# A change to a kernel

A Trainium2 kernel in Tile. Each change is traced through the code before it is run; then its result is given, and at the end why.

## The inputs

The reference program's inputs, by name, type and shape:

~~~text
x: float32 [3125, 256]
src: int32 [103125]
dst: int32 [103125]
L0_gnn_W_rel: float32 [256, 512]
L0_gnn_b_rel: float32 [512]
L0_gnn_W_root: float32 [256, 512]
L0_gnn_W_ih: float32 [2048, 512]
L0_gnn_W_hh: float32 [2048, 512]
L0_gnn_b_ih: float32 [2048]
L0_gnn_b_hh: float32 [2048]
L0_gnn_W_fc: float32 [512, 256]
L0_gnn_b_fc: float32 [256]
L0_mix_kln_weight: float32 [8, 1, 32]
L0_mix_kln_bias: float32 [8, 1, 32]
L0_mix_vln_weight: float32 [8, 1, 32]
L0_mix_vln_bias: float32 [8, 1, 32]
L0_ffn_Wr: float32 [256, 8]
L0_ffn_br: float32 [8]
L0_ffn_ln_g: float32 [8, 256]
L0_ffn_ln_b: float32 [8, 256]
L0_ffn_W1: float32 [8, 256, 1024]
L0_ffn_b1: float32 [8, 1024]
L0_ffn_W2: float32 [8, 1024, 256]
L0_ffn_b2: float32 [8, 256]
~~~

## The kernel

This version passes the check below. Parts that the changes do not touch are left out, as marked.

~~~python
from contextlib import ExitStack
import concourse.bass as bass
import concourse.tile as tile
from concourse import mybir
from concourse.bass import ds
from concourse.masks import make_identity
from concourse._compat import with_exitstack
F32 = mybir.dt.float32
I32 = mybir.dt.int32
BF16 = mybir.dt.bfloat16
F32R = mybir.dt.float32r
AF = mybir.ActivationFunctionType
OP = mybir.AluOpType
AX = mybir.AxisListType
N = 3125
C = 256
P = 126
T = 25
LAST = N - (T - 1) * P
NP = T * P
TQ = 4
KC = C // 128
HEADS = 8
HC = C // HEADS
DH = 512
KH = DH // 128
NE = 8
HID = 1024
KF = HID // 128
LN_EPS = 1e-5
MIX_EPS = 1e-5
D = 6
NG = NP // D
GQ = 5
GP = NG // GQ
SB = 256
NX = N // SB + 1
NBLK = 2 * N // SB + NE
SURE = 2 * N // SB + NE // 2
R = -(-N // SB) * SB
ROW = C + NE + 1
XROWS = NE * R + SB
KS = 2 * KC + KF
G = 8
GE = 256
GH = GE // 128
DT = D * T
BANK = 3
AC = 252
TB = 5
FAR = 1 << 20
MAGIC = 12582912.0
NONE = 3e38
@with_exitstack
def gps_layer(
    ctx: ExitStack,
    tc: tile.TileContext,
    n_edges: int,
    x, src, dst,
    W_rel, b_rel, W_root, W_ihT, b_ih, b_hh, W_fc, b_fc,
    kln_w, kln_b, vln_w, vln_b,
    Wr, br, ln_g, ln_b, W1, b1, W2, b2,
    out,
):
    nc = tc.nc
    NCP = src.shape[1]
    ROWS = -(-(NP + 128) // 128) * 128
    const = ctx.enter_context(tc.tile_pool(name="const", bufs=1))
    main = ctx.enter_context(tc.tile_pool(name="main", bufs=1))
    gw = ctx.enter_context(tc.tile_pool(name="gw", bufs=1))
    stat = ctx.enter_context(tc.tile_pool(name="stat", bufs=4))
    psum = ctx.enter_context(tc.tile_pool(name="psum", bufs=1, space=bass.MemoryType.PSUM))
    dram = ctx.enter_context(tc.tile_pool(name="dram", bufs=1, space=bass.MemoryType.DRAM))
    def ps_tr():
        return psum.tile([128, 512], F32, tag="tr", name="ps_tr", bufs=2)
    def ps_mm():
        return psum.tile([128, 512], F32, tag="mm", name="ps_mm", bufs=3)
    def ps_o():
        return psum.tile([128, 512], F32, tag="o", name="ps_o", bufs=3)
    def rows_of(vec, n, parts):
        return bass.AP(tensor=vec.tensor, offset=vec.offset, ap=[[0, parts], [1, n]])
    xn_dram = dram.tile([NP, C], F32, name="xn_dram")
    xT_dram = dram.tile([128, KC, NP], F32, name="xT_dram")
    root_dram = dram.tile([128, KH, NP], F32, name="root_dram")
    agg_dram = dram.tile([ROWS, C], F32, name="agg_dram")
    xs_dram = dram.tile([XROWS, ROW], F32, name="xs_dram")
    acc_dram = dram.tile([N + 128, C], F32, name="acc_dram")
    ends_dram = dram.tile([NCP + GH, 128, 2], F32, name="ends_dram")
    def tiles_of(ap, t0, t1):
        return ap[t0 * P:t1 * P, :].rearrange("(t p) c -> p t c", p=P)
    def load_nodes(to, t0, t1):
        if t1 == T:
            nc.vector.memset(to[:, T - 1 - t0, :], 0.0)
            nc.sync.dma_start(to[:LAST, T - 1 - t0, :], x[(T - 1) * P:N, :])
            t1 = T - 1
        if t1 > t0:
            nc.sync.dma_start(to[:, :t1 - t0, :], tiles_of(x, t0, t1))
    aggT = main.tile([128, KC, NP], F32, name="aggT")
    edges = ExitStack()
    ep = edges.enter_context(tc.tile_pool(name="edges", bufs=1))
    rowT = ep.tile([128, NG, GH], BF16, name="rowT")
    keyT = ep.tile([128, NG, GH], BF16, name="keyT")
    hi = ep.tile([P, T, C], F32R, name="hi")
    lo = ep.tile([P, T, C], F32R, name="lo")
    two = ep.tile([128, 1, DT, GH], BF16, name="two")
    jp = edges.enter_context(tc.tile_pool(name="adj", bufs=2))
    A0 = jp.tile([P, T, AC], F32R, name="A0", bufs=1)
    nodes = ExitStack()
    np_ = nodes.enter_context(tc.tile_pool(name="nodes", bufs=1))
    xn = np_.tile([P, T, C], F32, name="xn")
    found = ExitStack()
    sp = found.enter_context(tc.tile_pool(name="find", bufs=1, side="right"))
    raw = sp.tile([128, 2, NCP], I32, name="raw")
    firsts = sp.tile([GP, NCP], I32, name="firsts")
    behind = sp.tile([128, NCP], I32, name="behind")
    nc.vector.memset(behind[96:, :], FAR)
    wroot = gw.tile([128, KC, DH], F32, name="wroot")
    nc.sync.dma_start(raw[:, 0, :], dst)
    nc.sync.dma_start(raw[:, 1, :], src)
    nc.sync.dma_start(firsts, dst[0:1, :].to_broadcast([GP, NCP]))
    for b in range(T // TB):
        load_nodes(xn[:, b * TB:(b + 1) * TB, :], b * TB, (b + 1) * TB)
        if b == 1:
            nc.sync.dma_start(wroot, W_root.rearrange("(k p) m -> p k m", p=128))
    nc.sync.dma_start(behind[:112, :], dst[1:113, :])
    nc.sync.dma_start(behind[111:127, :], dst[112:, :])
    nc.sync.dma_start(behind[127:, :NCP - 1], dst[0:1, 1:])
    ident = const.tile([128, 128], F32, name="ident")
    make_identity(nc, ident)
    cols = const.tile([128, 128], F32, name="cols")
    nc.gpsimd.iota(cols, pattern=[[1, 128]], base=0, channel_multiplier=0,
                   allow_small_or_imprecise_dtypes=True)
    part = const.tile([128, 1], F32, name="part")
    nc.gpsimd.iota(part, pattern=[[0, 1]], base=0, channel_multiplier=1,
                   allow_small_or_imprecise_dtypes=True)
    limit = sp.tile([GP, GQ], F32, name="limit")
    nc.gpsimd.iota(limit, pattern=[[D * GP, GQ]], base=0, channel_multiplier=D,
                   allow_small_or_imprecise_dtypes=True)
    ones = const.tile([128, 128], F32, name="ones")
    nc.vector.memset(ones, 1.0)
    eps = const.tile([128, 1], F32, name="eps")
    nc.vector.memset(eps, LN_EPS)
    two_f = sp.tile([128, DT], F32, name="two_f")
    nc.gpsimd.iota(two_f, pattern=[[1, DT]], base=0, channel_multiplier=0,
                   allow_small_or_imprecise_dtypes=True)
    def moments(srcs):
        n = len(srcs)
        mv = stat.tile([P, TB, 2], F32, name="mv")
        for i, ap in enumerate(srcs):
            st = stat.tile([P, 6], F32, name="bn")
            nc.vector.bn_stats(st, ap)
            nc.vector.bn_aggr(mv[:, i, :], st)
        rs = stat.tile([P, TB], F32, name="rs")
        nc.scalar.activation(rs[:, :n], mv[:, :n, 1], AF.Sqrt, bias=eps[:P])
        nc.vector.reciprocal(rs[:, :n], rs[:, :n])
        return mv, rs
    def layernorm(dst_ap, src_ap):
        mv, rs = moments([src_ap])
        nc.vector.tensor_scalar(dst_ap, src_ap, mv[:, 0, 0:1], rs[:, 0:1],
                                op0=OP.subtract, op1=OP.mult)
    def transposed(dst_ap, srcs):
        pt = ps_tr()
        for i, s in enumerate(srcs):
            nc.tensor.transpose(pt[:, i * P:(i + 1) * P], s, ident[:P, :P])
        nc.vector.tensor_copy(dst_ap, pt[:, :len(srcs) * P])
    kvbd = const.tile([128, KC, 128], F32, name="kvbd")
    def columns_of(ap, k, name):
        of = gw.tile([128, k], F32, name=name)
        nc.sync.dma_start(of, ap)
        return of
    brel = columns_of(b_rel, KH, "brel")
    wcol = gw.tile([128, 2, KC], F32, name="wcol")
    for i, ap in enumerate((kln_w, kln_b)):
        nc.sync.dma_start(wcol[:, i, :], ap.rearrange("(k p) -> p k", p=128))
    wrow = gw.tile([128, 2, KC, 128], F32, name="wrow")
    for i, ap in enumerate((vln_w, vln_b)):
        nc.sync.dma_start(wrow[:, i].rearrange("p k c -> p (k c)"), rows_of(ap, C, 128))
    bfc = gw.tile([P, 1, C], F32, name="bfc")
    nc.sync.dma_start(bfc[:, 0, :], rows_of(b_fc, C, P))
    bg = columns_of(b_ih, 4 * KH, "bg").rearrange("p (g k) -> p g k", g=4)
    bg2 = columns_of(b_hh, 4 * KH, "bg2").rearrange("p (g k) -> p g k", g=4)
    wr = gw.tile([128, KC, NE], F32, name="wr")
    nc.sync.dma_start(wr, Wr.rearrange("(k p) e -> p k e", p=128))
    brb = gw.tile([P, 1, NE], F32, name="brb")
    nc.sync.dma_start(brb[:, 0, :], rows_of(br, NE, P))
    small = gw.tile([128, KS, NE], F32, name="small")
    ofs = [columns_of(ap, NE * k, f"of{k}{i}")
           for i, (ap, k) in enumerate(((ln_g, KC), (ln_b, KC), (b1, KF)))]
    total_i = const.tile([128, 1], I32, name="total_i")
    def find():
        rows = sp.tile([128, NCP // 128 + 1, 128, 2], F32, name="rows", tag="both")
        nr = -(-NCP // 128)
        nf, left = NCP // 128, NCP % 128
        nc.gpsimd.memset(rows[:, nf, :, 0], float(FAR))
        nc.gpsimd.memset(rows[:, nf, :, 1], 0.0)
        for i in range(2):
            ends = sp.tile([128, NCP], F32, name="ends", tag="ends", bufs=2)
            nc.vector.tensor_copy(ends, raw[:, i, :])
            for r in range(0, nr, 4):
                pt = ps_tr()
                m = min(4, nr - r)
                for j in range(m):
                    w = min(128, NCP - 128 * (r + j))
                    nc.tensor.transpose(pt[:w, 128 * j:128 * j + 128],
                                        ends[:, 128 * (r + j):128 * (r + j) + w], ident)
                whole_ = m if NCP >= 128 * (r + m) else m - 1
                if whole_:
                    nc.scalar.copy(rows[:, r:r + whole_, :, i],
                                   pt[:, :whole_ * 128].rearrange("p (r e) -> p r e", e=128))
                if whole_ < m:
                    nc.scalar.copy(rows[:left, r + whole_, :, i],
                                   pt[:left, whole_ * 128:m * 128])
        nc.scalar.dma_start(ends_dram[:nf * 128, :, :].rearrange("(r p) e o -> p r e o", p=128),
                            rows[:, :nf, :, :])
        pins.append(nc.scalar.dma_start(ends_dram[nf * 128:, :, :], rows[:left + GH, nf, :, :]))
        below = sp.tile([GP, GQ], F32, name="below")
        scr = sp.tile([GP, NCP], F32, name="scr", tag="ends", bufs=2)
        for q in range(GQ):
            nc.vector.tensor_scalar(scr, firsts, limit[:, q:q + 1], None, op0=OP.is_lt, op1=OP.add,
                                    accum_out=below[:, q:q + 1])
        at = sp.tile([GP, GQ], F32, name="at")
        nc.vector.tensor_scalar(at, below, -1.0, 0.0, op0=OP.add, op1=OP.max)
        at_i = sp.tile([GP, GQ], I32, name="at_i")
        pins.append(nc.vector.tensor_copy(at_i, at))
        near = sp.tile([GP, GQ, 128, 2], F32, name="near", tag="near")
        for q in range(GQ):
# ... lines 227 to 234 left out
        begin_i = sp.tile([GP, GQ], I32, name="begin_i")
        nc.vector.scalar_tensor_tensor(begin_i, at, 128.0, below, op0=OP.mult, op1=OP.add)
        both = sp.tile([GP, GQ, GE, 2], F32, name="both", tag="both")
# ... lines 238 to 244 left out
        st_ = sp.tile([GP, GQ, GE], F32, name="st_", tag="near")
        full = sp.tile([128, GQ], F32, name="full")
# ... lines 247 to 259 left out
        wrong = const.tile([128, 2], F32, name="wrong")
        order = sp.tile([128, NCP], F32, name="order", tag="ends", bufs=2)
# ... lines 262 to 266 left out
        total_f = const.tile([128, 1], F32, name="total_f")
        nc.vector.tensor_reduce(total_f, pw[:, :2], AX.X, OP.add)
        off = const.tile([128, 1], F32, name="off")
        nc.vector.tensor_scalar(off, total_f, 1.0, float(FAR), op0=OP.min, op1=OP.mult)
        nc.vector.tensor_copy(total_i, total_f)
        for q in range(GQ):
            pt = ps_tr()
            for o, of in enumerate((g_src, key)):
                for h in range(GH):
                    nc.tensor.transpose(pt[:, (o * GH + h) * GP:(o * GH + h + 1) * GP],
                                        of[:, q, h * 128:h * 128 + 128], ident[:GP, :GP])
            nc.scalar.copy(rowT[:, q * GP:(q + 1) * GP, :],
                           pt[:, :GH * GP].rearrange("p (h g) -> p g h", h=GH))
            nc.vector.tensor_scalar(keyT[:, q * GP:(q + 1) * GP, :],
                                    pt[:, GH * GP:2 * GH * GP].rearrange("p (h g) -> p g h", h=GH),
                                    off, None, op0=OP.add)
    def norm(b):
        s = slice(TB * b, TB * b + TB)
        mv, rs = moments([xn[:, t, :] for t in range(s.start, s.stop)])
        for i, t in enumerate(range(s.start, s.stop)):
            nc.vector.tensor_scalar(xn[:, t, :], xn[:, t, :], mv[:, i, 0:1], rs[:, i:i + 1],
                                    op0=OP.subtract, op1=OP.mult)
        nc.scalar.copy(hi[:, s, :], xn[:, s, :])
        nc.sync.dma_start(tiles_of(xn_dram, s.start, s.stop), xn[:, s, :])
    def root(t0):
        ts = range(t0, min(T, t0 + TQ))
        n = len(ts) * P
        xt = np_.tile([128, KC, TQ * P], F32, name="xt", bufs=2)
        for k in range(KC):
            pt = ps_tr()
            for i, t in enumerate(ts):
                nc.tensor.transpose(pt[:, i * P:(i + 1) * P], xn[:, t, 128 * k:128 * k + 128],
                                    ident[:P, :P])
            nc.scalar.copy(xt[:, k, :n], pt[:, :n])
        nc.sync.dma_start(xT_dram[:, :, t0 * P:t0 * P + n], xt[:, :, :n])
        for m in range(KH):
            pm = ps_mm()
            for k in range(KC):
                nc.tensor.matmul(pm[:, :n], wroot[:, k, 128 * m:128 * m + 128], xt[:, k, :n],
                                 start=(k == 0), stop=(k == KC - 1))
            hr = np_.tile([128, TQ * P], F32, name="hr", bufs=6)
            nc.scalar.activation(hr[:, :n], pm[:, :n], AF.Identity, bias=brel[:, m:m + 1])
            nc.sync.dma_start(root_dram[:, m, t0 * P:t0 * P + n], hr[:, :n])
    def build(A, g, c0, m):
        hr = jp.tile([128, BANK, P, GH], BF16, name="hr")
        hk = jp.tile([128, BANK, DT, GH], BF16, name="hk")
        for to, of, w in ((hr, rowT, P), (hk, keyT, DT)):
            row = nc.vector.tensor_tensor(
                to[:, :m], two[:, :, :w, :].to_broadcast([128, m, w, GH]),
                of[:, g:g + m, None, :].to_broadcast([128, m, w, GH]), OP.is_equal)
        pa = ps_mm()
        for i in range(m):
            for h in range(GH):
                mm = nc.tensor.matmul(pa[:P, i * DT:(i + 1) * DT], hr[:, i, :, h], hk[:, i, :, h],
                                      start=(h == 0), stop=(h == GH - 1))
        copy = nc.scalar.copy(A[:, :, c0:c0 + m * D],
                              pa[:P, :m * DT].rearrange("p (d t) -> p t d", t=T))
        return mm, row, copy
    cuts = [*range(0, NP, AC), NP]
    chunks = list(zip(cuts, cuts[1:]))
    def builds(A, c):
        d0, d1 = chunks[c]
        for d in range(d0, d1, BANK * D):
            yield build(A, d // D, d - d0, min(BANK, (d1 - d) // D))
    pins = []
    steps = find()
    next(steps)
    with ExitStack() as queued:
        for ins in pins:
            queued.enter_context(tc.issue_after(ins.ins))
        norm(0)
    root(0)
    norm(1)
    next(steps)
    nc.vector.tensor_copy(two[:, 0], two_f[:, :, None].to_broadcast([128, DT, GH]))
    root(TQ)
    norm(2)
    root(2 * TQ)
    for _ in steps:
        pass
    norm(3)
    root(3 * TQ)
    norm(4)
    found.close()
    for b in range(T // TB):
        u = slice(b * TB, b * TB + TB)
        nc.vector.tensor_tensor(lo[:, u, :], xn[:, u, :], hi[:, u, :], OP.subtract)
    parts = builds(A0, 0)
    for t0 in range(4 * TQ, T, TQ):
        root(t0)
        for _ in range(5):
            next(parts, None)
    nodes.close()
    gl = ctx.enter_context(tc.tile_pool(name="gl", bufs=1, side="right"))
    wrel = gl.tile([128, KC, DH], F32, name="wrel")
    nc.sync.dma_start(wrel, W_rel.rearrange("(k p) m -> p k m", p=128))
    wih = gl.tile([128, KH, 3, DH], F32, name="wih")
# ... lines 364 to 366 left out
    wfc = gl.tile([128, KH, C], F32, name="wfc")
    nc.sync.dma_start(wfc, W_fc.rearrange("(k p) m -> p k m", p=128))
    keep = ctx.enter_context(tc.tile_pool(name="keep", bufs=1, side="right"))
    nc.gpsimd.tensor_tensor(bg, bg, bg2, OP.add)
    o = 0
    for of in ofs:
# ... lines 373 to 375 left out
    tri = keep.tile([P, P], BF16, name="tri")
    nc.gpsimd.tensor_scalar(tri, cols[:P, :P], part[:P], None, op0=OP.is_gt)
    onesb = keep.tile([P, 128], BF16, name="onesb")
    nc.gpsimd.memset(onesb, 1.0)
    first = keep.tile([128, 1, NE], F32, name="first")
    nc.gpsimd.tensor_scalar(first[:, 0, :], cols[:, :NE], float(R), None, op0=OP.mult)
    token = keep.tile([P, T], I32, name="token")
    nc.gpsimd.iota(token, pattern=[[P, T]], base=0, channel_multiplier=1)
    valid = keep.tile([P, 1], F32, name="valid")
    nc.gpsimd.tensor_scalar(valid, part[:P], float(LAST), None, op0=OP.is_lt)
    seen = keep.tile([P, NE], BF16, name="seen")
    nc.gpsimd.memset(seen, 0.0)
    heads = keep.tile([128, 128], F32, name="heads")
    nc.gpsimd.memset(heads, 0.0)
    for i in range(128 // HC):
        nc.gpsimd.memset(heads[i * HC:(i + 1) * HC, i * HC:(i + 1) * HC], 1.0 / N)
    blank = keep.tile([128, ROW], F32, name="blank")
    nc.gpsimd.memset(blank, 0.0)
    nc.gpsimd.iota(blank[:, C + NE:].bitcast(I32), pattern=[[0, 1]], base=N, channel_multiplier=1)
    xs_b = xs_dram.rearrange("(n p) c -> p n c", p=128)
    nb = XROWS // 128
    FILL = 53
    mix = ExitStack()
    mp = mix.enter_context(tc.tile_pool(name="mix", bufs=2, side="right"))
    pkv = []
    nh = TB * HEADS
    batches = {}
    def halves(v):
        return [v.rearrange("p (t k h) c -> p t k h c", t=TB, k=KC)[:, :, h] for h in range(KC)]
    def fetch(b):
        q = mp.tile([P, nh, HC], F32, name="q")
        nc.sync.dma_start(q.rearrange("p (t h) c -> p t (h c)", t=TB),
                          tiles_of(xn_dram, TB * b, TB * b + TB))
        batches[b] = (q,)
    def differences(b):
        q, = batches[b]
        mean = stat.tile([P, nh], F32, name="hmean", bufs=2)
        nc.vector.tensor_reduce(mean, q, AX.X, OP.add)
        nc.vector.tensor_scalar(mean, mean, 1.0 / HC, None, op0=OP.mult)
        nc.gpsimd.tensor_tensor(q, q, mean[:, :, None].to_broadcast([P, nh, HC]), OP.subtract)
    def squares(b):
        dn = mp.tile([P, TB, KC, 132], F32, name="dn")
        nc.gpsimd.memset(dn[:, :, :, 128:], 1.0)
        parts = [dn[:, :, h, :128].rearrange("p t (h c) -> p t h c", c=HC) for h in range(KC)]
        batches[b] += dn, parts
        for h in range(KC):
            nc.scalar.activation(parts[h], halves(batches[b][0])[h], AF.Square)
    def sums(b):
        std = stat.tile([P, nh, 1], F32, name="hstd", bufs=2)
        for h in range(KC):
            nc.vector.tensor_reduce(halves(std)[h][:, :, :, 0], batches[b][2][h], AX.X, OP.add)
        batches[b] += (std,)
    def deviations(b):
        std = batches[b][3]
        nc.scalar.activation(std, std, AF.Sqrt, scale=1.0 / (HC - 1))
    def normed(b):
        q, dn, parts, std = batches[b]
        nc.vector.tensor_scalar(std, std, MIX_EPS, None, op0=OP.add)
        nc.vector.reciprocal(std, std)
        for h in range(KC):
            nc.gpsimd.tensor_tensor(parts[h], halves(q)[h],
                                    halves(std)[h].to_broadcast([P, TB, HEADS // KC, HC]), OP.mult)
    def products(b):
        if not pkv:
            pkv.extend(ps_tr() for _ in range(KC))
        q, dn, parts, std = batches.pop(b)
        for i in range(TB):
            t = TB * b + i
            n = P if t < T - 1 else LAST
            for h in range(KC):
                nc.tensor.matmul(pkv[h][:, :132], dn[:n, i, h, :128], dn[:n, i, h, :],
                                 start=(t == 0), stop=(t == T - 1))
    def mixed():
        for h in range(KC):
            S = mp.tile([128, 132], F32, name="S")
            nc.vector.tensor_copy(S, pkv[h][:, :132])
            kw, kb = wcol[:, 0, h:h + 1], wcol[:, 1, h:h + 1]
            vw, vb = wrow[:, 0, h, :], wrow[:, 1, h, :]
            pt = ps_mm()
            nc.tensor.transpose(pt[:, :128], S[:, 128:129].to_broadcast([128, 128]), ident)
            kn = mp.tile([128, 128], F32, name="kn")
            nc.vector.tensor_scalar(kn, S[:, :128], kw, None, op0=OP.mult)
            nc.vector.scalar_tensor_tensor(kn, pt[:, :128], kb, kn, op0=OP.mult, op1=OP.add)
            k1 = mp.tile([128, 1], F32, name="k1")
            nc.vector.tensor_scalar(k1, kb, float(N), None, op0=OP.mult)
            nc.vector.scalar_tensor_tensor(k1, S[:, 128:129], kw, k1, op0=OP.mult, op1=OP.add)
            nc.vector.tensor_tensor(kn, kn, vw, OP.mult)
            nc.vector.scalar_tensor_tensor(kn, vb, k1, kn, op0=OP.mult, op1=OP.add)
            nc.vector.tensor_tensor(kn, kn, heads, OP.mult)
            nc.vector.tensor_tensor(kvbd[:, h, :], kn, ident, OP.add)
    def inputs(t0):
        n = min(TQ, T - t0) * P
        xT = inp.tile([128, KC, TQ * P], F32, name="xT")
        nc.sync.dma_start(xT[:, :, :n], xT_dram[:, :, t0 * P:t0 * P + n])
        root = inp.tile([128, KH, TQ * P], F32, name="root", bufs=1)
        nc.sync.dma_start(root[:, :, :n], root_dram[:, :, t0 * P:t0 * P + n])
        return xT, root
    queue = {}
    nb_ = T // TB
    for b in range(nb_):
        for c, i, step in ((b, 7, fetch), (b + 1, 1, differences), (b + 1, 6, squares),
                           (b + 1, 9, sums), (b + 1, 11, deviations), (b + 2, 1, normed),
                           (b + 2, 9, products)):
            queue.setdefault((c, i), []).append((step, b))
    with tc.tile_pool(name="odd", bufs=1) as op_:
        As = [A0, op_.tile([P, T, AC], F32R, name="A1")]
        for c, (d0, d1) in enumerate(chunks):
            n = d1 - d0
            A = As[c % 2]
            parts = builds(As[(c + 1) % 2], c + 1) if c + 1 < len(chunks) else iter(())
            pg = [ps_o() for _ in range(KC)]
            def bank(i):
                built = next(parts, None)
                if built is None:
                    return
                with ExitStack() as queued:
                    for ins in built:
                        queued.enter_context(tc.issue_after(ins.ins))
                    for step, b in queue.pop((c, i), ()):
                        step(b)
            for t in range(T):
                for k in range(KC):
                    for of in (hi, lo):
                        last = nc.tensor.matmul(pg[k][:, :n], of[:, t, 128 * k:128 * k + 128],
                                                A[:, t, :n], start=(t == 0 and of is hi),
                                                stop=(t == T - 1 and of is lo))
                if t % 2:
                    bank(t // 2)
            for i in range(T // 2, -(-AC // (BANK * D))):
                bank(i)
            for k in range(KC):
                nc.vector.tensor_copy(aggT[:, k, d0:d1], pg[k][:, :n])
            if c == nb_ + 3:
                mixed()
                mix.close()
                inp = ctx.enter_context(tc.tile_pool(name="inp", bufs=2, side="right"))
                ready = inputs(0)
            i = FILL * (c - 2 - nb_)
            if 0 <= i < nb:
                w = min(FILL, nb - i)
                fill = nc.sync.dma_start(xs_b[:, i:i + w, :],
                                         blank[:, None, :].to_broadcast([128, w, ROW]))
                tc.add_manual_dep(fill.ins, last.ins.name, mybir.DependencyInfo(
                    mybir.DependencyClass.Sync, mybir.DependencyReason.DATA), reason="later")
    assert not queue
    edges.close()
    total = nc.values_load(total_i[0:1, 0:1], min_val=0, max_val=128 * NCP + NG)
    with tc.If(total > 0):
        with tc.tile_pool(name="any", bufs=1) as ap_:
            zero = ap_.tile([128, C], F32, name="zero")
# ... lines 526 to 528 left out
            before = ap_.tile([128, 128], F32, name="before")
            nc.vector.tensor_scalar(before, cols, part, None, op0=OP.is_lt)
            spare = ap_.tile([128, 1], F32, name="spare")
            nc.vector.tensor_scalar(spare, part, float(NP), None, op0=OP.add)
            with tc.For_i(0, NCP, 1) as g:
                ge = ap_.tile([128, 2], I32, name="ge")
                nc.sync.dma_start(ge[:, 0:1], src[:, ds(g, 1)])
                nc.sync.dma_start(ge[:, 1:2], dst[:, ds(g, 1)])
                gd = ap_.tile([128, 1], F32, name="gd")
                nc.vector.tensor_copy(gd, ge[:, 1:2])
                real = ap_.tile([128, 1], F32, name="real")
                nc.vector.tensor_scalar(real, gd, float(N), None, op0=OP.is_lt)
                xg = ap_.tile([128, C], F32, name="xg")
# ... lines 542 to 546 left out
                same = ap_.tile([128, 128], F32, name="same")
# ... lines 548 to 550 left out
                sums = ap_.tile([128, C], F32, name="sums")
                nc.scalar.copy(sums, po[:, :C])
                scr2 = ap_.tile([128, 128], F32, name="scr2")
                rank = ap_.tile([128, 1], F32, name="rank")
                nc.vector.scalar_tensor_tensor(scr2, same, 1.0, before, op0=OP.mult,
                                               op1=OP.mult, accum_out=rank)
                lead = ap_.tile([128, 1], F32, name="lead")
                nc.vector.scalar_tensor_tensor(lead, rank, 0.0, real, op0=OP.is_equal, op1=OP.mult)
                to = ap_.tile([128, 1], F32, name="to")
                nc.vector.tensor_tensor(to, gd, spare, OP.subtract)
                nc.vector.tensor_tensor(to, to, lead, OP.mult)
                to_i = ap_.tile([128, 1], I32, name="to_i")
# ... lines 563 to 566 left out
            for t0 in range(0, T, TQ):
                ts = range(t0, min(T, t0 + TQ))
                ag = ap_.tile([P, TQ, C], F32, name="ag")
# ... lines 570 to 577 left out
    ew = ctx.enter_context(tc.tile_pool(name="ew", bufs=3, side="right"))
    with tc.tile_pool(name="gnn", bufs=1) as hp, tc.tile_pool(name="rt", bufs=2) as rp:
        CT = TQ * P
        def chunk(t0):
# ... lines 582 to 585 left out
            base = rp.tile([P, TQ, C], F32, name="base")
# ... lines 587 to 590 left out
            hT = hp.tile([128, KH, CT], F32, name="hT")
# ... lines 592 to 599 left out
            hl = hp.tile([128, KH, CT], F32, name="hl")
            for m in range(KH):
                act = hp.tile([128, 3, CT], F32, name="act", bufs=2)
# ... lines 603 to 613 left out
            xl = rp.tile([P, TQ, C], F32, name="xl")
            rows = rp.tile([P, TQ, ROW], F32, name="rows")
# ... lines 616 to 628 left out
            lT = rp.tile([128, KC, CT], F32, name="lT", bufs=1)
# ... lines 630 to 638 left out
            def wide(name):
                return rp.tile([P, TQ, NE], F32, name=name)[:, :nt, :]
            def row(name):
                return rp.tile([P, TQ], F32, name=name)[:, :nt]
            def over(r):
                return r[:, :, None].to_broadcast(shape)
# ... lines 645 to 673 left out
            chosen = rp.tile([P, TQ, NE], BF16, name="chosen")[:, :nt, :]
# ... lines 675 to 683 left out
            prior = rp.tile([P, TQ, NE], BF16, name="prior")
# ... lines 685 to 695 left out
            for r in range(2):
                mine = wide(f"mine{r}")
                nc.vector.tensor_tensor(mine, slot, hits[r], OP.mult)
                at = rp.tile([P, TQ], F32, name=f"at{r}")
                nc.vector.tensor_reduce(at[:, :nt], mine, AX.X, OP.add)
                at_i = rp.tile([P, TQ], I32, name=f"at_i{r}")
# ... lines 702 to 712 left out
    ND = NBLK - NE
    with tc.tile_pool(name="plan", bufs=1) as lp:
        steps = lp.tile([128, 1, NX - 1], F32, name="steps")
        nc.vector.tensor_scalar(steps[:, 0, :], cols[:, :NX - 1], 1.0, float(SB),
                                op0=OP.add, op1=OP.mult)
        upto = lp.tile([128, NE, NE], F32, name="upto")
# ... lines 719 to 722 left out
        held = lp.tile([128, NE], F32, name="held")
        nc.vector.tensor_copy(held, pc)
        full = lp.tile([128, NE, NX - 1], F32, name="full")
        nc.vector.tensor_tensor(full, held[:, :, None].to_broadcast([128, NE, NX - 1]),
                                steps.to_broadcast([128, NE, NX - 1]), OP.is_gt)
        more = lp.tile([128, 1, NE], F32, name="more")
        nc.vector.tensor_reduce(more[:, 0, :], full, AX.X, OP.add)
        nc.vector.tensor_tensor(upto, upto, more.to_broadcast([128, NE, NE]), OP.mult)
        ends = lp.tile([128, 1, NE], F32, name="ends")
        nc.vector.tensor_reduce(ends[:, 0, :], upto, AX.X, OP.add)
        past = lp.tile([128, ND, NE], F32, name="past")
        nc.vector.tensor_tensor(past, cols[:, :ND, None].to_broadcast([128, ND, NE]),
                                ends.to_broadcast([128, ND, NE]), OP.is_ge)
        who = lp.tile([128, ND, 1], F32, name="who")
        nc.vector.tensor_reduce(who[:, :, 0], past, AX.X, OP.add)
        nc.vector.tensor_tensor(past, past, more.to_broadcast([128, ND, NE]), OP.mult)
        gone = lp.tile([128, ND], F32, name="gone")
        nc.vector.tensor_reduce(gone, past, AX.X, OP.add)
        nc.vector.tensor_tensor(gone, cols[:, :ND], gone, OP.subtract)
        nc.vector.tensor_scalar(gone, gone, 1.0, float(SB), op0=OP.add, op1=OP.mult)
        nc.vector.scalar_tensor_tensor(gone, who[:, :, 0], float(R), gone, op0=OP.mult, op1=OP.add)
        nc.vector.tensor_scalar(gone, gone, float(NE * R), None, op0=OP.min)
        begin_i = keep.tile([128, ND], I32, name="begin_i")
        nc.vector.tensor_copy(begin_i, gone)
        is_who = keep.tile([128, ND, NE], F32, name="is_who")
        nc.vector.tensor_tensor(is_who, who.to_broadcast([128, ND, NE]),
                                cols[:, None, :NE].to_broadcast([128, ND, NE]), OP.is_equal)
        nc.vector.tensor_scalar(gone, who[:, :, 0], float(NE - 1), None, op0=OP.min)
        who_i = keep.tile([128, ND], I32, name="who_i")
        nc.vector.tensor_copy(who_i, gone)
        used_i = keep.tile([128, 1], I32, name="used_i")
        nc.vector.tensor_copy(used_i, ends[:, 0, NE - 1:])
    SP = (mybir.EngineType.SP,)
    NH = SB // 128
    with tc.tile_pool(name="ffn", bufs=2) as fp:
        def block(b):
            if b < NE:
                begin, e = b * R, b
                xs_b, w1_b, w2_b = xs_dram[begin:begin + SB, :], W1[e], W2[e]
                b2_b = b2[e:e + 1, :]
            else:
                j = b - NE
                begin = nc.values_load(begin_i[0:1, j:j + 1], engines=SP, min_val=0, max_val=NE * R)
                e = nc.values_load(who_i[0:1, j:j + 1], engines=SP, min_val=0, max_val=NE - 1)
                xs_b = xs_dram[ds(begin, SB), :]
                w1_b, w2_b = (w[ds(e, 1), :, :].rearrange("o r m -> (o r) m") for w in (W1, W2))
                b2_b = b2[ds(e, 1), :]
            w1 = ew.tile([128, KC, HID], F32, name="w1")
            w2 = ew.tile([128, KF, C], F32, name="w2")
            nc.sync.dma_start(w1, w1_b.rearrange("(k p) m -> p k m", p=128))
            nc.sync.dma_start(w2, w2_b.rearrange("(k p) m -> p k m", p=128))
            b2s = ew.tile([128, C], F32, name="b2s")
# ... lines 775 to 777 left out
            else:
                all_ = fp.tile([128, KS, NE], F32, name="all_")
                nc.vector.tensor_tensor(all_, small,
                                        is_who[:, j:j + 1, :].to_broadcast([128, KS, NE]), OP.mult)
                sm = fp.tile([128, KS], F32, name="sm")
                nc.vector.tensor_reduce(sm, all_, AX.X, OP.add)
            lng, lnb, b1s = sm[:, :KC], sm[:, KC:2 * KC], sm[:, 2 * KC:]
            xs = fp.tile([128, NH, ROW], F32, name="xs", bufs=3)
# ... lines 786 to 791 left out
            xe = fp.tile([128, KC, SB], F32, name="xe")
            for k in range(KC):
                nc.vector.tensor_scalar(xe[:, k, :], pt[:, k * SB:(k + 1) * SB],
                                        lng[:, k:k + 1], lnb[:, k:k + 1], op0=OP.mult, op1=OP.add)
            hf = fp.tile([128, KF, SB], F32, name="hf")
            for m in range(KF):
                pm = ps_mm()[:, :SB]
                for k in range(KC):
                    nc.tensor.matmul(pm, w1[:, k, 128 * m:128 * m + 128], xe[:, k, :],
                                     start=(k == 0), stop=(k == KC - 1))
                nc.scalar.activation(hf[:, m, :], pm, AF.Gelu, bias=b1s[:, m:m + 1])
            for h in range(NH):
                if b < NE:
                    gate = xs[:, h, C + e:C + e + 1]
                else:
                    gate = fp.tile([128, 1], F32, name="gate", bufs=4)
                    scr = fp.tile([128, NE], F32, name="scr", bufs=4)
                    nc.vector.scalar_tensor_tensor(scr, xs[:, h, C:C + NE], 1.0, is_who[:, j, :],
                                                   op0=OP.mult, op1=OP.mult, accum_out=gate)
                po = ps_o()[:, :C]
                for m in range(KF):
                    nc.tensor.matmul(po, hf[:, m, 128 * h:128 * h + 128], w2[:, m, :],
                                     start=(m == 0), stop=(m == KF - 1))
                y = fp.tile([128, C], F32, name="y", bufs=4)
                nc.vector.tensor_tensor(y, po, b2s, OP.add)
                nc.vector.tensor_scalar(y, y, gate, None, op0=OP.mult)
                nc.gpsimd.indirect_dma_start(
                    out=acc_dram[:, :],
                    out_offset=bass.IndirectOffsetOnAxis(ap=xs[:, h, C + NE:].bitcast(I32), axis=0),
                    in_=y, in_offset=None, compute_op=OP.add)
        for b in range(SURE):
            block(b)
        used = nc.values_load(used_i[0:1, 0:1], min_val=0, max_val=ND)
        for b0, b1 in ((SURE, SURE + 1), (SURE + 1, NBLK)):
            with tc.If(used > b0 - NE):
                for b in range(b0, b1):
                    block(b)
    nc.sync.dma_start(out, acc_dram[:N, :])
def kernel(**inputs):
    import numpy as _np
    import concourse.bacc as _bacc
    import concourse.tile as _tile
# ... lines 834 to 837 left out
    n_pad = -n_edges % (128 * G)
    def edges(v, fill):
        return _np.concatenate([v, _np.full(n_pad, fill, v.dtype)]).reshape(-1, 128).T
    def columns(v):
        return v.reshape(-1, 128).T
# ... lines 843 to 869 left out
    for name, v in ordered.items():
        v = _np.ascontiguousarray(v)
        arrays[f"in_{name}_dram"] = v
        args.append(nc.dram_tensor(f"in_{name}_dram", v.shape, _mybir.dt.from_np(v.dtype),
                                   kind="ExternalInput").ap())
    args.append(nc.dram_tensor("out_0_dram", a["x"].shape, F32, kind="ExternalOutput").ap())
# ... lines 876 to 880 left out
~~~

## The check

Each version is built for the chip and then run in the instruction-level simulator with its race detector on. The run must end, and the outputs must be finite and agree with the reference within bounds. A version can fail by a data race, a semaphore race, a deadlock, NaN or inf, wrong values, a read of memory that it has not written, or a refusal by the build. The simulator fills memory that was never written with NaN and refuses most reads of bytes that still belong to an earlier tile. Tile gives a tile its slot at its first write; tiles of one tag take their slots in the order in which the code first writes them, while other ready work may be reordered; a deadlock over slots is found when the kernel is built.

## Change 1, to the kernel above

~~~diff
--- before.py
+++ after.py
@@ -47,6 +47,7 @@
 DT = D * T
 BANK = 3
 AC = 252
+NB = AC // (BANK * D)
 TB = 5
 FAR = 1 << 20
 MAGIC = 12582912.0
@@ -115,13 +116,18 @@
     behind = sp.tile([128, NCP], I32, name="behind")
     nc.vector.memset(behind[96:, :], FAR)
     wroot = gw.tile([128, KC, DH], F32, name="wroot")
-    nc.sync.dma_start(raw[:, 0, :], dst)
-    nc.sync.dma_start(raw[:, 1, :], src)
-    nc.sync.dma_start(firsts, dst[0:1, :].to_broadcast([GP, NCP]))
+    def columns_of(ap, k, name):
+        of = gw.tile([128, k], F32, name=name)
+        nc.sync.dma_start(of, ap)
+        return of
     for b in range(T // TB):
         load_nodes(xn[:, b * TB:(b + 1) * TB, :], b * TB, (b + 1) * TB)
-        if b == 1:
+        if b == 0:
+            nc.sync.dma_start(raw[:, 0, :], dst)
+            nc.sync.dma_start(raw[:, 1, :], src)
             nc.sync.dma_start(wroot, W_root.rearrange("(k p) m -> p k m", p=128))
+            nc.sync.dma_start(firsts, dst[0:1, :].to_broadcast([GP, NCP]))
+            brel = columns_of(b_rel, KH, "brel")
     nc.sync.dma_start(behind[:112, :], dst[1:113, :])
     nc.sync.dma_start(behind[111:127, :], dst[112:, :])
     nc.sync.dma_start(behind[127:, :NCP - 1], dst[0:1, 1:])
@@ -164,11 +170,6 @@
             nc.tensor.transpose(pt[:, i * P:(i + 1) * P], s, ident[:P, :P])
         nc.vector.tensor_copy(dst_ap, pt[:, :len(srcs) * P])
     kvbd = const.tile([128, KC, 128], F32, name="kvbd")
-    def columns_of(ap, k, name):
-        of = gw.tile([128, k], F32, name=name)
-        nc.sync.dma_start(of, ap)
-        return of
-    brel = columns_of(b_rel, KH, "brel")
     wcol = gw.tile([128, 2, KC], F32, name="wcol")
     for i, ap in enumerate((kln_w, kln_b)):
         nc.sync.dma_start(wcol[:, i, :], ap.rearrange("(k p) -> p k", p=128))
@@ -195,7 +196,7 @@
         nc.gpsimd.memset(rows[:, nf, :, 1], 0.0)
         for i in range(2):
             ends = sp.tile([128, NCP], F32, name="ends", tag="ends", bufs=2)
-            nc.vector.tensor_copy(ends, raw[:, i, :])
+            nc.scalar.copy(ends, raw[:, i, :])
             for r in range(0, nr, 4):
                 pt = ps_tr()
                 m = min(4, nr - r)
@@ -212,7 +213,7 @@
                                    pt[:left, whole_ * 128:m * 128])
         nc.scalar.dma_start(ends_dram[:nf * 128, :, :].rearrange("(r p) e o -> p r e o", p=128),
                             rows[:, :nf, :, :])
-        pins.append(nc.scalar.dma_start(ends_dram[nf * 128:, :, :], rows[:left + GH, nf, :, :]))
+        nc.scalar.dma_start(ends_dram[nf * 128:, :, :], rows[:left + GH, nf, :, :])
         below = sp.tile([GP, GQ], F32, name="below")
         scr = sp.tile([GP, NCP], F32, name="scr", tag="ends", bufs=2)
         for q in range(GQ):
@@ -284,10 +285,11 @@
         s = slice(TB * b, TB * b + TB)
         mv, rs = moments([xn[:, t, :] for t in range(s.start, s.stop)])
         for i, t in enumerate(range(s.start, s.stop)):
-            nc.vector.tensor_scalar(xn[:, t, :], xn[:, t, :], mv[:, i, 0:1], rs[:, i:i + 1],
-                                    op0=OP.subtract, op1=OP.mult)
+            normed = nc.vector.tensor_scalar(xn[:, t, :], xn[:, t, :], mv[:, i, 0:1], rs[:, i:i + 1],
+                                             op0=OP.subtract, op1=OP.mult)
         nc.scalar.copy(hi[:, s, :], xn[:, s, :])
         nc.sync.dma_start(tiles_of(xn_dram, s.start, s.stop), xn[:, s, :])
+        return normed
     def root(t0):
         ts = range(t0, min(T, t0 + TQ))
         n = len(ts) * P
@@ -330,13 +332,11 @@
             yield build(A, d // D, d - d0, min(BANK, (d1 - d) // D))
     pins = []
     steps = find()
-    next(steps)
-    with ExitStack() as queued:
-        for ins in pins:
-            queued.enter_context(tc.issue_after(ins.ins))
-        norm(0)
+    with tc.issue_after(norm(0).ins):
+        next(steps)
     root(0)
-    norm(1)
+    with tc.issue_after(pins.pop().ins):
+        norm(1)
     next(steps)
     nc.vector.tensor_copy(two[:, 0], two_f[:, :, None].to_broadcast([128, DT, GH]))
     root(TQ)
@@ -399,6 +399,7 @@
     mp = mix.enter_context(tc.tile_pool(name="mix", bufs=2, side="right"))
     pkv = []
     nh = TB * HEADS
+    MS = -(-nh // NB)
     batches = {}
     def halves(v):
         return [v.rearrange("p (t k h) c -> p t k h c", t=TB, k=KC)[:, :, h] for h in range(KC)]
@@ -407,38 +408,42 @@
         nc.sync.dma_start(q.rearrange("p (t h) c -> p t (h c)", t=TB),
                           tiles_of(xn_dram, TB * b, TB * b + TB))
         batches[b] = (q,)
-    def differences(b):
+    def means(b):
         q, = batches[b]
         mean = stat.tile([P, nh], F32, name="hmean", bufs=2)
         nc.vector.tensor_reduce(mean, q, AX.X, OP.add)
-        nc.vector.tensor_scalar(mean, mean, 1.0 / HC, None, op0=OP.mult)
-        nc.gpsimd.tensor_tensor(q, q, mean[:, :, None].to_broadcast([P, nh, HC]), OP.subtract)
-    def squares(b):
-        dn = mp.tile([P, TB, KC, 132], F32, name="dn")
-        nc.gpsimd.memset(dn[:, :, :, 128:], 1.0)
-        parts = [dn[:, :, h, :128].rearrange("p t (h c) -> p t h c", c=HC) for h in range(KC)]
-        batches[b] += dn, parts
-        for h in range(KC):
-            nc.scalar.activation(parts[h], halves(batches[b][0])[h], AF.Square)
-    def sums(b):
-        std = stat.tile([P, nh, 1], F32, name="hstd", bufs=2)
-        for h in range(KC):
-            nc.vector.tensor_reduce(halves(std)[h][:, :, :, 0], batches[b][2][h], AX.X, OP.add)
-        batches[b] += (std,)
+        nc.vector.tensor_scalar(mean, mean, -1.0 / HC, None, op0=OP.mult)
+        batches[b] += (mean,)
+    def differences(b, i):
+        q, mean = batches[b]
+        for j in range(MS * i, min(nh, MS * i + MS)):
+            nc.scalar.activation(q[:, j, :], q[:, j, :], AF.Identity, bias=mean[:, j:j + 1])
+    def squares(b, h):
+        if h == 0:
+            dn = mp.tile([P, TB, KC, 132], F32, name="dn", bufs=1)
+            nc.gpsimd.memset(dn[:, :, :, 128:], 1.0)
+            std = stat.tile([P, nh, 1], F32, name="hstd", bufs=2)
+            batches[b] += (dn, [dn[:, :, h, :128].rearrange("p t (h c) -> p t h c", c=HC)
+                                for h in range(KC)], std)
+        nc.scalar.activation(batches[b][3][h], halves(batches[b][0])[h], AF.Square)
+    def sums(b, h):
+        nc.vector.tensor_reduce(halves(batches[b][4])[h][:, :, :, 0], batches[b][3][h],
+                                AX.X, OP.add)
     def deviations(b):
-        std = batches[b][3]
+        std = batches[b][4]
         nc.scalar.activation(std, std, AF.Sqrt, scale=1.0 / (HC - 1))
-    def normed(b):
-        q, dn, parts, std = batches[b]
+    def scales(b):
+        std = batches[b][4]
         nc.vector.tensor_scalar(std, std, MIX_EPS, None, op0=OP.add)
         nc.vector.reciprocal(std, std)
-        for h in range(KC):
-            nc.gpsimd.tensor_tensor(parts[h], halves(q)[h],
-                                    halves(std)[h].to_broadcast([P, TB, HEADS // KC, HC]), OP.mult)
+    def normed(b, h):
+        q, _, _, parts, std = batches[b]
+        nc.vector.tensor_tensor(parts[h], halves(q)[h],
+                                halves(std)[h].to_broadcast([P, TB, HEADS // KC, HC]), OP.mult)
     def products(b):
         if not pkv:
             pkv.extend(ps_tr() for _ in range(KC))
-        q, dn, parts, std = batches.pop(b)
+        dn = batches.pop(b)[2]
         for i in range(TB):
             t = TB * b + i
             n = P if t < T - 1 else LAST
@@ -473,10 +478,12 @@
     queue = {}
     nb_ = T // TB
     for b in range(nb_):
-        for c, i, step in ((b, 7, fetch), (b + 1, 1, differences), (b + 1, 6, squares),
-                           (b + 1, 9, sums), (b + 1, 11, deviations), (b + 2, 1, normed),
-                           (b + 2, 9, products)):
-            queue.setdefault((c, i), []).append((step, b))
+        for c, i, step, *of in (
+                (0, 7, fetch), (0, 11, means), *((1, i, differences, i) for i in range(NB)),
+                (2, 1, squares, 0), (2, 2, squares, 1), (2, 4, sums, 0), (2, 5, sums, 1),
+                (2, 7, deviations), (2, 9, scales), (2, 10, normed, 0), (2, 11, normed, 1),
+                (3, 1, products)):
+            queue.setdefault((2 * b + c, i), []).append((step, b, *of))
     with tc.tile_pool(name="odd", bufs=1) as op_:
         As = [A0, op_.tile([P, T, AC], F32R, name="A1")]
         for c, (d0, d1) in enumerate(chunks):
@@ -491,27 +498,27 @@
                 with ExitStack() as queued:
                     for ins in built:
                         queued.enter_context(tc.issue_after(ins.ins))
-                    for step, b in queue.pop((c, i), ()):
-                        step(b)
+                    for step, *of in queue.pop((c, i), ()):
+                        step(*of)
+            i = 0
             for t in range(T):
                 for k in range(KC):
                     for of in (hi, lo):
                         last = nc.tensor.matmul(pg[k][:, :n], of[:, t, 128 * k:128 * k + 128],
                                                 A[:, t, :n], start=(t == 0 and of is hi),
                                                 stop=(t == T - 1 and of is lo))
-                if t % 2:
-                    bank(t // 2)
-            for i in range(T // 2, -(-AC // (BANK * D))):
-                bank(i)
+                while i < min(NB, t * NB // (T - 3)):
+                    bank(i)
+                    i += 1
             for k in range(KC):
-                nc.vector.tensor_copy(aggT[:, k, d0:d1], pg[k][:, :n])
-            if c == nb_ + 3:
+                nc.scalar.copy(aggT[:, k, d0:d1], pg[k][:, :n])
+            if c == 2 * nb_ + 1:
                 mixed()
                 mix.close()
                 inp = ctx.enter_context(tc.tile_pool(name="inp", bufs=2, side="right"))
                 ready = inputs(0)
-            i = FILL * (c - 2 - nb_)
-            if 0 <= i < nb:
+            i = FILL * c // 2
+            if c % 2 == 0 and i < nb:
                 w = min(FILL, nb - i)
                 fill = nc.sync.dma_start(xs_b[:, i:i + w, :],
                                          blank[:, None, :].to_broadcast([128, w, ROW]))
~~~

### Trace

1. The hunks, in order.
 - `NB = AC // (BANK * D)` = 252 // 18 = 14.
 - Loads: `raw`, `firsts`, `wroot` and `brel` move inside `b == 0`; `columns_of` moves up.
 - `find`: `ends` is cast by ScalarE, and one pin goes.
 - `norm` returns its last `tensor_scalar`; `norm(0)` precedes `next(steps)`, and `norm(1)` is queued behind `pins.pop()`.
 - Mixing: `means`, per-head `differences`, split `squares`, `sums` and `normed`; `dn` gets `bufs=1`; a new timetable.
 - Chunk loop: new bank pacing, the `aggT` copy on ScalarE, `mixed` at c = 11, and fills on even c.

2. Loads. `columns_of` needs only `gw` and `nc`, both defined above its new place. `of{k}{i}`, `bg` and `bg2` call it later, so the name exists. `brel` is made once, at b = 0, and is read in `root`. The three destinations `raw[:, 0, :]`, `raw[:, 1, :]` and `firsts` are still written whole before `find`, in code order. This closes.

3. Is `nc.scalar.copy(ends, raw[:, i, :])` legal and exact? `raw` is I32 in SBUF and `ends` is F32 in SBUF, both 128 partitions. The Trainium skill says ScalarE computes in FP32 internally; node numbers near 3125 and FAR = 2^20 are below 2^24, so a numeric cast is exact. The skill does not list ScalarE's integer inputs, so a small doubt stays. `ends` has two slots: its third user, `scr`, waits for the transposes of the first `ends`, which need no `scr`.

4. `find` against `norm`. `norm(0)` reads only `xn[:, 0:5]`, `eps` and stat tiles, all defined earlier. `issue_after(normed)` places DVE work of the first part of `find` behind it, and nothing in `norm(0)` needs `find`, so there is no cycle. Can `pins.pop()` meet an empty list? The lines of `find` up to `pins.append(nc.vector.tensor_copy(at_i, at))` show no `yield`, so the first `next(steps)` runs past it. Further pins or yields may lie in omitted lines 227 to 234, but the list is non-empty. `norm(1)` behind the `at_i` copy: that copy needs `firsts`, `limit` and a `scr` slot, none of which comes from `norm(1)`. `root(0)` takes `tr` slots after those of `find`'s first part, and those printed transposes are evacuated by ScalarE without `root`. The local `normed` in `norm` does not touch the later function of that name.

5. Timetable. Cuts are 0, 252, ..., 3024, 3150: 13 chunks, the last 126 wide. Chunk c builds c + 1, so c = 0..10 have 14 banks, c = 11 has 126 / 18 = 7 and c = 12 none. Does `bank`'s early return drop a step? For b = 0 the steps are (0,7), (0,11), (1,0..13), (2,1..11), (3,1). For b = 4 they are (8,7), (8,11), (9,0..13), (10,1..11), (11,1). The only key at c = 11 is bank 1, below 7. `assert not queue` holds.

6. Pacing: `min(14, t * 14 // 22)`. t = 0 and 1 give 0, t = 2 gives 1, t = 11 gives 7, t = 22 gives 14; each bank is called once in order. `i` is reset per chunk, and `bank` has its own parameter. At c = 12 it returns each time.

7. Differences. MS = ceil(40 / 14) = 3: i = 0 does heads 0..2, i = 6 does 18..20, i = 13 does 39. All 40 are covered once. `mean` is now scaled by -1/HC, and `Identity` with bias gives q - mean. The bias `mean[:, j:j + 1]` is [126, 1] F32, and the skill gives ACTIVATE a per-partition pointer bias. In place over the same 32 columns, it follows `means`' read of all `q` by Tile's dependency.

8. Tuple positions. After `fetch` (q,); after `means` (q, mean), which `differences` unpacks as two; after `squares(b, 0)` the tuple is q, mean, dn, parts, std. `squares(b, 1)` reads [3] and [0]; `sums` [4] and [3]; `scales` and `deviations` [4]; `normed` unpacks five; `products` pops [2] = dn. The order 1, 2, 4, 5, 7, 9, 10, 11 writes both halves of `std` before the Sqrt, then adds eps, takes the reciprocal and multiplies. The squares are overwritten only after `sums` reads them. Columns 128..131 of `dn` get 1.0 for every batch.

9. Slots. Does `dn` with one slot stall into a cycle? dn(0) is written at (2,1) and last read by products at (3,1); dn(1) is first written at (4,1). Its write waits on matmuls issued a whole chunk before. q(0) lives from (0,7) to (2,11), q(1) from (2,7), q(2) from (4,7): two slots suffice. `hmean` and `hstd` overlap less than their two slots. Mix storage shrinks by one `dn`, 5 * 2 * 132 * 4 = 5280 bytes.

10. PSUM. `pkv` takes both `tr` slots at c = 3 and holds them to `mixed` at c = 11; the roots and `find` are over, and `mixed` transposes through `ps_mm`. Products start at t = 0 and stop at t = 24, with n = 101 there. Each `pkv` tile has its own bank, so no other group's first matmul clears its bits. Could the moved `aggT` copy collide with a matmul or jam ACT? It reads `pg` after its last matmul; the next chunk takes the third `o` slot, and its second waits for the copy. The ACT work before that copy comprises build copies for c + 1, which need `ps_mm` results and A's older readers, and differences; none needs the next chunk's `pg`.

11. `normed` moves to DVE: output and both inputs are SBUF, start at partition 0, and `std` is broadcast in its last dimension. The skill's quadrant hang needs two different start quadrants, so it does not apply.

12. Fills. XROWS = 8 * 3328 + 256 = 26880, nb = 210. c = 0, 2, 4, 6 give i = 0, 53, 106, 159 with widths 53, 53, 53, 51; c = 8 gives 212 and stops. All rows are covered before use. `blank` is written before the loop. The wait on `last` of chunk c blocks SP only behind matmuls that depend on no later fetch: fetch(1) feeds products at c = 5, while that fill waits at most on c = 2.

13. At c = 11, `mixed` runs after products(4) at bank 1 of the same chunk, then `mix.close()` and `inp` follow. All 5 batches have been accumulated, so `kvbd` is complete.

14. Weighing. No fault was found. The riskiest access is the single `dn` slot reused at (4,1), closed by products at (3,1); beside it stands the ScalarE cast from I32. Omitted parts of `find` leave some doubt about order. The forecast is a pass.

Verdict before the run: it passes the check (chance of passing: 86 in 100).

### Result

The version passed the check.

## Why change 1 passed

A near version produced NaN or inf:

~~~text
NonfiniteError: xs_dram_76 has 48230 nan elements, 71.09375%
~~~

From that version to this one (the hunks that bear on the fault; 4 others are left out):

~~~diff
--- before.py
+++ after.py
@@ -391,4 +390,10 @@
     for i in range(128 // HC):
         nc.gpsimd.memset(heads[i * HC:(i + 1) * HC, i * HC:(i + 1) * HC], 1.0 / N)
+    blank = keep.tile([128, ROW], F32, name="blank")
+    nc.gpsimd.memset(blank, 0.0)
+    nc.gpsimd.iota(blank[:, C + NE:].bitcast(I32), pattern=[[0, 1]], base=N, channel_multiplier=1)
+    xs_b = xs_dram.rearrange("(n p) c -> p n c", p=128)
+    nb = XROWS // 128
+    FILL = 53
     mix = ExitStack()
     mp = mix.enter_context(tc.tile_pool(name="mix", bufs=2, side="right"))
@@ -513,4 +518,11 @@
                 inp = ctx.enter_context(tc.tile_pool(name="inp", bufs=2, side="right"))
                 ready = inputs(0)
+            i = FILL * c // 2
+            if c % 2 == 0 and i < nb:
+                w = min(FILL, nb - i)
+                fill = nc.sync.dma_start(xs_b[:, i:i + w, :],
+                                         blank[:, None, :].to_broadcast([128, w, ROW]))
+                tc.add_manual_dep(fill.ins, last.ins.name, mybir.DependencyInfo(
+                    mybir.DependencyClass.Sync, mybir.DependencyReason.DATA), reason="later")
     assert not queue
     edges.close()
@@ -811,9 +808,4 @@
                                      start=(k == 0), stop=(k == KC - 1))
                 nc.scalar.activation(hf[:, m, :], pm, AF.Gelu, bias=b1s[:, m:m + 1])
-            to = fp.tile([128, NH], I32, name="to", bufs=4)
-            for h in range(NH):
-                nc.vector.tensor_scalar(to[:, h:h + 1], xs[:, h, C + NE:].bitcast(I32),
-                                        real[:, b, h:h + 1], spare[:, b, h:h + 1],
-                                        op0=OP.mult, op1=OP.add)
             for h in range(NH):
                 if b < NE:
@@ -833,5 +825,5 @@
                 nc.gpsimd.indirect_dma_start(
                     out=acc_dram[:, :],
-                    out_offset=bass.IndirectOffsetOnAxis(ap=to[:, h:h + 1], axis=0),
+                    out_offset=bass.IndirectOffsetOnAxis(ap=xs[:, h, C + NE:].bitcast(I32), axis=0),
                     in_=y, in_offset=None, compute_op=OP.add)
         for b in range(SURE):
~~~

The place most easily broken is the re-timed fill. `block` takes `SB` = 256 rows of `xs_dram`, although an expert need not have 256 tokens, so rows that no token wrote must hold finite data. This change starts fills on even `c` with `i = FILL * c // 2`: i = 0, 53, 106, 159, widths 53, 53, 53, 51. They cover 210 groups of 128 rows, exactly `XROWS` = 26880. `blank` gives zeros and, in the last column, the spare index N + partition.

The near version has neither `blank` nor the fill. Its message fits one block: 256 × 265 = 67840 elements, and 48230 = 182 × 265, which is 71.09375%. So 182 whole rows were never written and 74 were. Its `to` only redirects the scatter index computed from `xs`; it does not stop the read of those rows. The passing version scatters by `xs[:, h, C + NE:].bitcast(I32)`, so the fill also supplies its spare index.

The deciding rule is the check's: memory never written is NaN. The message names the tensor, not the instruction; the load is likely the reader, its lines being left out. That the token rows follow the fill rests on Tile's dependencies, as the scatter lines are left out too.

The trace in hindsight. The forecast was right. Step 12 decided the point the near version breaks: its starts 0, 53, 106, 159, its widths and nb = 210 all recount correctly, and 212 ends the series. Step 10's list of the ACT work before the `aggT` copy is incomplete: on even chunks it also holds the `AF.Square` activations of `squares` and the `AF.Sqrt` of `deviations`, which do not need the next chunk's `pg` either. The last step ranked the single `dn` slot as the riskiest access and did not name NaN from unfilled rows, though step 12 had covered them. The result settles, for the simulator, the doubt of step 3 about the I32 source of `nc.scalar.copy`; the chip was not run. Step 4 left lines 227 to 234 open, and "covered before use" in step 12 leaned on left-out scatter and load lines; the pass raises no fault there.

To carry over. When a change re-times the fill of a padded DRAM buffer whose readers take fixed-size blocks, recount the fill's starts and widths against the full row count; redirecting the index of the unused rows does not make reading them safe.
